# A change to a kernel

A Trainium2 kernel in raw Bass. Each change is traced through the code before it is run; then its result is given, and at the end why.

## The inputs

From the reference program:

~~~python
kernel_name = 'mk_decoder_postln_d2_seqx_r4_1d9c9b'
~~~

The reference program's inputs, by name, type and shape:

~~~text
x: float32 [4, 512, 256]
ctx_1024: float32 [4, 512, 256]
L0_attn_W_in: float32 [256, 256]
L0_attn_b_in: float32 [256]
L0_attn_W_lam: float32 [256, 256]
L0_attn_b_lam: float32 [256]
L0_attn_W_gate: float32 [256, 256]
L0_attn_b_gate: float32 [256]
L0_attn_W_out: float32 [256, 256]
L0_attn_b_out: float32 [256]
L0_attn_gamma: float32 [256]
L0_attn_beta: float32 [256]
L0_xattn_W_ih: float32 [1024, 512]
L0_xattn_W_hh: float32 [1024, 256]
L0_xattn_b_ih: float32 [1024]
L0_xattn_b_hh: float32 [1024]
L0_xattn_Wq: float32 [256, 256]
L0_xattn_Wout: float32 [256, 512]
L0_xattn_b_out: float32 [256]
L0_ffn_router_w: float32 [256, 8]
L0_ffn_router_b: float32 [8]
L0_ffn_we_gate: float32 [8, 256, 256]
L0_ffn_we_up: float32 [8, 256, 256]
L0_ffn_we_down: float32 [8, 256, 256]
L1_attn_x_r: float32 [256]
L1_attn_x_w: float32 [256]
L1_attn_x_k: float32 [256]
L1_attn_x_v: float32 [256]
L1_attn_x_a: float32 [256]
L1_attn_x_g: float32 [256]
L1_attn_k_k: float32 [256]
L1_attn_k_a: float32 [256]
L1_attn_r_k: float32 [16, 16]
L1_attn_W_r: float32 [256, 256]
L1_attn_W_k: float32 [256, 256]
L1_attn_W_v: float32 [256, 256]
L1_attn_W_o: float32 [256, 256]
L1_attn_w_lora_a: float32 [256, 64]
L1_attn_w_lora_b: float32 [64, 256]
L1_attn_w_lora_bias: float32 [256]
L1_attn_a_lora_a: float32 [256, 64]
L1_attn_a_lora_b: float32 [64, 256]
L1_attn_a_lora_bias: float32 [256]
L1_attn_g_lora_a: float32 [256, 128]
L1_attn_g_lora_b: float32 [128, 256]
L1_attn_g_lora_bias: float32 [256]
L1_attn_gn_weight: float32 [256]
L1_attn_gn_bias: float32 [256]
L1_xattn_Wq: float32 [256, 256]
L1_xattn_bq: float32 [256]
L1_xattn_Wk: float32 [256, 256]
L1_xattn_bk: float32 [256]
L1_xattn_Wv: float32 [256, 256]
L1_xattn_bv: float32 [256]
L1_ffn_gate_w: float32 [4, 256]
L1_ffn_eg: float32 [4, 688, 256]
L1_ffn_eu: float32 [4, 688, 256]
L1_ffn_ed: float32 [4, 256, 688]
L1_ffn_sg: float32 [688, 256]
L1_ffn_su: float32 [688, 256]
L1_ffn_sd: float32 [256, 688]
~~~

## The kernel

This version passes the check below. Parts that the changes do not touch are left out, as marked.

~~~python
import math
from contextlib import ExitStack
import numpy as np
import concourse.bass as bass
from concourse import mybir
F32 = mybir.dt.float32
F32R = mybir.dt.float32r
ALU = mybir.AluOpType
ACT = mybir.ActivationFunctionType
AX_X = mybir.AxisListType.X
AX_XY = mybir.AxisListType.XY
P = 128
BATCH, SEQ, DIM = 4, 512, 256
KC = DIM // P
TOK = BATCH * SEQ
NB = 512
BLOCKS = TOK // NB
QUARTERS = 4
STRIP = P // QUARTERS
SHIFT = BATCH
LN_EPS = 1e-5
class Scope:
    def __init__(self, nc):
        self.nc = nc
        self.stack = ExitStack()
        self.running = ExitStack()
        self.sems = []
# ... lines 28 to 42 left out
    def sb(self, name, shape, dtype=F32):
        return self.stack.enter_context(self.nc.sbuf_tensor(name, shape, dtype))
    def ps(self, name, shape):
        return self.stack.enter_context(self.nc.psum_tensor(name, shape, F32))
    def sem(self, name):
        self.sems.append(self.stack.enter_context(self.nc.semaphore(name)))
        return self.sems[-1]
    def block(self):
        return self.running.enter_context(self.nc.Block())
def over_chunks(ap, n=KC):
    return ap.unsqueeze(1).to_broadcast([ap.shape[0], n, ap.shape[1]])
class LayerNorm:
    def __init__(self, s, name, mean_ps, var_ps, width=NB):
# ... lines 56 to 59 left out
        self.y_ready = s.sem(f"{name}_y_ready")
# ... lines 61 to 66 left out
    def mean(self, pe, n, y, ones):
        pe.wait_ge(self.y_ready, n + 1)
        for k in range(KC):
            mm = pe.matmul(self.mean_ps, ones, y(k), start=(k == 0), stop=(k == KC - 1))
        mm.then_inc(self.mean_ready, 1)
    def deviation(self, dve, n, y):
        dve.wait_ge(self.mean_ready, n + 1)
        dve.tensor_tensor(self.d[:, :, :], y, over_chunks(self.mean_ps), ALU.subtract)\
           .then_inc(self.d_ready, 1)
    def squares(self, act, n):
        act.wait_ge(self.d_ready, n + 1)
        act.activation(self.sq[:, :, :], self.d[:, :, :], ACT.Square).then_inc(self.sq_ready, 1)
    def variance(self, pe, n, ones):
        pe.wait_ge(self.sq_ready, n + 1)
        for k in range(KC):
            mm = pe.matmul(self.var_ps, ones, self.sq[:, k, :], start=(k == 0), stop=(k == KC - 1))
        mm.then_inc(self.var_ready, 1)
    def root(self, act, n, eps):
        act.wait_ge(self.var_ready, n + 1)
        act.activation(self.rstd[:, :], self.var_ps, ACT.Sqrt, bias=eps).then_inc(self.std_ready, 1)
    def result(self, dve, n, out):
        dve.wait_ge(self.std_ready, n + 1)
        dve.reciprocal(self.rstd[:, :], self.rstd[:, :]).then_inc(self.rstd_ready, 1)
        dve.wait_ge(self.rstd_ready, n + 1)
        return dve.tensor_tensor(out, self.d[:, :, :], over_chunks(self.rstd[:, :]), ALU.mult)
# ... lines 92 to 98 left out
        gate = s.sb("rec_gate", [P, KC, NB])
# ... lines 100 to 105 left out
        gate_ps = s.ps("rec_gate_ps", [P, KC, NB])
# ... lines 107 to 111 left out
        loaded = s.sem("rec_loaded")
        proj_ready = {m: s.sem(f"rec_{m}_ready") for m in ("in", "gate", "lam")}
        kept = {m: s.sem(f"rec_{m}_kept") for m in ("in", "gate", "lam")}
# ... lines 115 to 120 left out
        LOADS = 10
# ... lines 122 to 139 left out
            def output(i):
                pe.wait_ge(hg_ready, i + 1)
                for o in range(KC):
                    for k in range(KC):
                        mm = pe.matmul(out_ps[:, o, :], w["out"][:, k, o * P:(o + 1) * P], hg[:, k, :],
                                       start=(k == 0), stop=(k == KC - 1))
                mm.then_inc(out_ready, 1)
# ... lines 147 to 247 left out
SRC = 512
# ... lines 249 to 251 left out
TILES = TOK // P
GATE_W = GATES * HID
HALF_W = 3 * STRIP
SPACE = 4
ROWS = SPACE * (BATCH - 1) + 1
PAD = SPACE
# ... lines 258 to 267 left out
def attention_lstm_phase(nc, d, g, next_weights):
    xg_dram = nc.dram_tensor("xg_rows", [XROWS, GATE_W], F32, kind="Internal").ap()
    with Scope(nc) as s:
# ... lines 271 to 275 left out
        ident = s.sb("lstm_ident", [P, P])
# ... lines 277 to 407 left out
        with Scope(nc) as q:
# ... lines 409 to 485 left out
            def _(sp):
                def load_x(t, u):
                    sp.dma_start(xg[0:BATCH, u, :], xg_dram[bass.ds(t * BATCH, BATCH), :]).then_inc(xg_loaded[u], 16)
# ... lines 489 to 495 stand in the diff
                        t = i * UNROLL + u
# ... lines 497 to 501 left out
            def _(pe):
# ... lines 503 to 722 left out
def norm_phase(nc, g, name, load=None, out=None):
    QT = NB // QUARTERS
    with Scope(nc) as s:
# ... lines 726 to 737 left out
        spread = s.sem(f"{name}_spread")
        x_done = s.sem(f"{name}_x_done")
# ... lines 740 to 784 left out
            def squares(i):
                act.wait_ge(d_ready, i + 1)
                act.activation(sq[:, i, :, :], d[:, i, :, :], ACT.Square).then_inc(sq_ready, 1)
# ... lines 788 to 794 left out
        def _(dve):
            def deviation(i):
                dve.wait_ge(mean_ready, i + 1)
                dve.tensor_tensor(d[:, i, :, :], x_cols(i), over_chunks(mean_ps[:, i, :]), ALU.subtract).then_inc(d_ready, 1)
            def result(i):
                dve.wait_ge(spread, i + 1)
                dve.tensor_tensor(x_cols(i), d[:, i, :, :], over_chunks(rstd_ps[:, i % 2, :]), ALU.mult).then_inc(x_done, 1)
# ... lines 802 to 809 left out
            result(BLOCKS - 1)
# ... lines 811 to 818 stand in the diff
        self.logits = s.sb(f"{name}_logits", [P, TB, E])
        self.expo = s.sb(f"{name}_expo", [P, TB, E])
        self.above = s.sb(f"{name}_above", [P, TB, E, E])
        self.same = s.sb(f"{name}_same", [P, TB, E, E])
        self.before = s.sb(f"{name}_before", [P, E, E])
# ... lines 824 to 830 stand in the diff
        self.logits_turned = s.sem(f"{name}_logits_turned")
# ... lines 832 to 836 left out
        self.weight_rows_ready = s.sem(f"{name}_weight_rows_ready")
        self.STEPS = 14 if softmax_first else 10
    def gpsimd(self, pool):
        pool.memset(self.before[:, :, :], 0.0).then_inc(self.filled, 1)
        pool.wait_ge(self.filled, 1)
        for e in range(1, self.n):
            ins = pool.memset(self.before[:, e, 0:e], 1.0)
        ins.then_inc(self.filled, 1)
    def sum_logits(self, pe, n, w, x):
        for k in range(KC):
            mm = pe.matmul(self.rows_ps, w[:, k, :], x(k), start=(k == 0), stop=(k == KC - 1))
        mm.then_inc(self.logit_rows_summed, 1)
    def turn_logits(self, pe, n, ident):
        pe.wait_ge(self.logit_rows_ready, n + 1)
        for c in range(TB):
            mm = pe.matmul(self.cols_ps[:, c, :], self.logit_rows[:, c * P:(c + 1) * P],
                           ident[0:self.n, 0:self.n], start=True, stop=True)
        mm.then_inc(self.logits_turned, 1)
    def turn_weights(self, pe, n, ident):
        pe.wait_ge(self.weights_ready, n + 1)
        for c in range(TB):
            mm = pe.matmul(self.rows_ps[:, c * P:(c + 1) * P], self.weights[:, c, :], ident, start=True, stop=True)
        mm.then_inc(self.weights_turned, 1)
# ... lines 860 to 870 stand in the diff
            at[0] += 1
            ins.then_inc(self.step, 1)
            dve.wait_ge(self.step, n * self.STEPS + at[0])
        def spread(ap):
            return ap.unsqueeze(2).to_broadcast([P, TB, E])
# ... lines 876 to 906 left out
    def __init__(self, name, routed, shared, inner, softmax_first):
        self.name, self.routed, self.softmax_first, self.inner = name, routed, softmax_first, inner
        self.order = [routed] * shared + list(range(routed))
        self.chunks = -(-inner // P)
        self.rows = -(-inner // self.chunks)
        self.last_rows = inner - (self.chunks - 1) * self.rows
    def rows_of(self, c):
        return self.rows if c < self.chunks - 1 else self.last_rows
class RawWeights:
    LOADS = 4
    def __init__(self, s, d, x):
        self.d, self.x = d, x
        self.gu = s.sb(f"{x.name}_raw_gu", [P, 2, 2, KC * x.inner])
        self.down = s.sb(f"{x.name}_raw_down", [P, 2, x.chunks * DIM])
        self.loaded = [s.sem(f"{x.name}_raw_loaded{n}") for n in range(2)]
    def load(self, sp, ei):
# ... lines 923 to 927 left out
        down = self.d[f"{x.name}_w_down"][e]
        kept = self.down[:, buf, :].rearrange("p (c n) -> p c n", c=x.chunks)
# ... lines 930 to 935 stand in the diff
    NP = 2 * IC
    HI, LO = range(2)
    with Scope(nc) as s:
        w_router = s.sb(f"{x.name}_w_router", [P, KC, E])
        b_router = s.sb(f"{x.name}_b_router", [E, 1])
        pick = s.sb(f"{x.name}_pick", [E, E, P])
        ident = s.sb(f"{x.name}_ident", [P, P])
        loaded = s.sem(f"{x.name}_loaded")
        LOADS = 4 if f"{x.name}_b_router" in d else 3
        def load(sp):
            sp.dma_start(w_router[:, :, :], d[f"{x.name}_w_router"]).then_inc(loaded, 16)
            sp.dma_start(pick[:, :, :], d["pick"][0:E, 0:E, :]).then_inc(loaded, 16)
            sp.dma_start(ident[:, :], d["ident"]).then_inc(loaded, 16)
            if LOADS == 4:
                sp.dma_start(b_router[:, :], d[f"{x.name}_b_router"]).then_inc(loaded, 16)
# ... lines 951 to 954 left out
        gu = s.sb(f"{x.name}_gu", [P, 2, NB])
        gu_in = s.sb(f"{x.name}_gu_in", [P, 2, 2, NB], F32R)
        spread = s.sb(f"{x.name}_spread", [P, NB])
        part = s.sb(f"{x.name}_part", [P, KC, NB])
        gate_ps = s.ps(f"{x.name}_gate_ps", [P, 2, NB])
        up_ps = s.ps(f"{x.name}_up_ps", [P, 2, NB])
        down_ps = s.ps(f"{x.name}_down_ps", [P, KC, NB])
        aux_ps = s.ps(f"{x.name}_aux_ps", [P, 2, NB])
# ... lines 963 to 968 left out
        gate_ready = s.sem(f"{x.name}_gate_ready")
        up_ready = s.sem(f"{x.name}_up_ready")
        silu_ready = s.sem(f"{x.name}_silu_ready")
        gu_ready = s.sem(f"{x.name}_gu_ready")
# ... lines 973 to 975 left out
        spread_ready = s.sem(f"{x.name}_spread_ready")
        down_ready = s.sem(f"{x.name}_down_ready")
        down_used = s.sem(f"{x.name}_down_used")
        x_done = s.sem(f"{x.name}_x_done")
        router = Router(s, f"{x.name}_router", E, x.softmax_first, aux_ps[0:E, 0, :],
                        aux_ps[:, 1, 0:TB * E].rearrange("p (c e) -> p c e", e=E))
# ... lines 982 to 986 left out
        def weighted(ei):
            return x.order[ei] < E
# ... lines 989 to 1198 left out
HEADS, HD = 16, 16
HALF = HD // 2
LORA = 64
LORA_G = 128
STEPS = P // BATCH
UNIT_KEY, DECAY, RECV, B_IN, KEY, VALUE = range(6)
VK_STEPS = 16
SA, OUT = range(2)
# ... lines 1207 to 1212 stand in the diff
    return ap.unsqueeze(2).to_broadcast([P, HEADS, HD])
# ... lines 1214 to 1221 stand in the diff
        wa_g = s.sb("rw_wa_g", [P, KC, LORA_G])
        wb = {m: s.sb(f"rw_wb_{m}", [n, DIM]) for m, n in (("w", LORA), ("a", LORA), ("g", LORA_G))}
        w_o = s.sb("rw_w_o", [P, KC, DIM])
        rows = s.sb("rw_rows", [P, 8, DIM])
        W_BIAS, A_BIAS, G_BIAS, K_K, K_A, R_K, GN_W, GN_B = range(8)
# ... lines 1227 to 1234 stand in the diff
            for m in "wa":
                sp.dma_start(wa[m][:, OWN, :, :], d[f"rw_wa_{m}"]).then_inc(loaded, 16)
            sp.dma_start(wa_g[:, :, :], d["rw_wa_g"]).then_inc(loaded, 16)
            for m in "wag":
                sp.dma_start(wb[m][:, :], d[f"rw_wb_{m}"]).then_inc(loaded, 16)
            sp.dma_start(w_o[:, :, :], d["rw_w_o"]).then_inc(loaded, 16)
# ... lines 1241 to 1247 stand in the diff
        lora_w = s.sb("rw_lora_w", [LORA, P])
        lora_a = s.sb("rw_lora_a", [LORA, P])
        lora_g = s.sb("rw_lora_g", [P, P])
        sig = s.sb("rw_sig", [P, 2, DIM])
        k = s.sb("rw_k", [P, DIM])
        kk = s.sb("rw_kk", [P, DIM])
# ... lines 1254 to 1259 left out
        gate = s.sb("rw_gate", [P, 2, DIM])
        bonus = s.sb("rw_bonus", [P, 2, DIM])
        sc = s.sb("rw_sc", [P, 2, SCAN_IN - 1, STEPS + 1, HD])
        sc_value = s.sb("rw_sc_value", [P, 2, STEPS, HALF])
        vk = s.sb("rw_vk", [P, VK_STEPS, HALF, HD])
        state = s.sb("rw_state", [P, 2, HALF, HD])
        terms = s.sb("rw_terms", [P, 3, HALF, HD])
        sums = s.sb("rw_sums", [P, 2, 2, HALF, STEPS])
        sab = s.sb("rw_sab", [P, HALF, HD])
        kept = s.sb("rw_kept", [P, HALF, HD])
        o = s.sb("rw_o", [P, DIM])
        mean = s.sb("rw_mean", [P, HEADS])
        dev = s.sb("rw_dev", [P, DIM])
        dev_sq = s.sb("rw_dev_sq", [P, DIM])
# ... lines 1274 to 1288 stand in the diff
        rkv_ready = s.sem("rw_rkv_ready")
# ... lines 1290 to 1293 left out
        g_ready = s.sem("rw_g_ready")
        zeroed = s.sem("rw_zeroed")
        sig_ready = s.sem("rw_sig_ready")
        decay_ready = s.sem("rw_decay_ready")
        rv_ready = s.sem("rw_rv_ready")
        kk_ready = s.sem("rw_kk_ready")
# ... lines 1300 to 1310 left out
        bonus_ready = s.sem("rw_bonus_ready")
        kv_turned = s.sem("rw_kv_turned")
        q_turned = s.sem("rw_q_turned")
        gate_ready = s.sem("rw_gate_ready")
        vk_ready = s.sem("rw_vk_ready")
        terms_ready = s.sem("rw_terms_ready")
        sums_ready = s.sem("rw_sums_ready")
        recv_carried = s.sem("rw_recv_carried")
        sab_ready = s.sem("rw_sab_ready")
        state_ready = s.sem("rw_state_ready")
# ... lines 1321 to 1329 left out
        affine = s.sem("rw_affine")
        gated_ready = s.sem("rw_gated_ready")
        gated_turned = s.sem("rw_gated_turned")
        o_col_ready = s.sem("rw_o_col_ready")
# ... lines 1334 to 1345 stand in the diff
        def by_batch(ap):
            return ap.rearrange("p k (b t) -> p k b t", b=BATCH)
        @block.tensor
        def _(pe):
            def sums(out, lhs, rhs):
                for part in (OWN, LAST):
                    for k in range(KC):
                        mm = pe.matmul(out, lhs(part, k), rhs(part, k), start=(part == OWN and k == 0),
                                       stop=(part == LAST and k == KC - 1))
# ... lines 1355 to 1409 stand in the diff
                act.activation(lora_w[:, :], col_ps[0:LORA, 2, :], ACT.Tanh).then_inc(inner_ready, 1)
                act.wait_ge(rkv_ready, m + 1)
                act.copy(q[:, RECV, :], rv_ps[:, 0, :])
                act.copy(q[:, VALUE, :], rv_ps[:, 1, :]).then_inc(rv_ready, 1)
# ... lines 1414 to 1419 stand in the diff
                act.activation(sig[:, :, :], wa_ps[:, :, :], ACT.Sigmoid).then_inc(sig_ready, 1)
                act.wait_ge(sig_ready, m + 1)
                act.mul(q[:, DECAY, :], sig[:, 0, :], math.exp(-0.5)).then_inc(decay_ready, 1)
            def project_norm(m):
                act.wait_ge(kk_floored, m + 1)
# ... lines 1425 to 1434 stand in the diff
                act.wait_ge(var_ready, c + 1)
                act.activation(var[:, :], var[:, :], ACT.Sqrt, scale=1.0 / HD, bias=g.eps[:, :]).then_inc(std_ready, 1)
# ... lines 1437 to 1461 stand in the diff
        def _(pool):
            def output_dev(c):
                pool.wait_ge(mean_ready, c + 1)
# ... lines 1465 to 1470 stand in the diff
                         (dev, dev, bonus[:, parity, :], ALU.add), (gated, dev, gate[:, parity, :], ALU.mult))
                for n, (out, a, b, op) in enumerate(steps):
                    ins = pool.tensor_tensor(out[:, :], a[:, :], b, op)
                    if n < len(steps) - 1:
                        ins.then_inc(affine, 1)
# ... lines 1476 to 1490 left out
            def project_unit_key(m):
                pool.wait_ge(kk_inverse, m + 1)
                pool.tensor_tensor(heads(q[:, UNIT_KEY, :]), heads(kk[:, :]), per_head(kk_norm[:, :]), ALU.mult).then_inc(unit_key_ready, 1)
                pool.wait_ge(unit_key_ready, m + 1)
                pool.tensor_tensor(q[:, B_IN, :], q[:, UNIT_KEY, :], sig[:, 1, :], ALU.mult).then_inc(b_in_ready, 1)
            def project_bonus(m, parity):
# ... lines 1497 to 1513 stand in the diff
            pool.wait_ge(w_mixed, 1)
# ... lines 1515 to 1521 stand in the diff
        def _(dve):
            def turn_blocks(parity, n):
                rows_of = q[:, n, :].rearrange("p (h j) -> p j h", j=HD).unsqueeze(2).to_broadcast([P, HD, 2, HEADS])
                late = 1 if n == RECV else 0
# ... lines 1526 to 1560 left out
            def output(t, c, parity):
# ... lines 1562 to 1568 left out
                elif t == 14:
                    dve.wait_ge(dev_sq_ready, c + 1)
                    dve.tensor_reduce(var[:, :], heads(dev_sq[:, :]), AX_X, ALU.add).then_inc(var_ready, 1)
# ... lines 1572 to 1574 left out
                elif t == 31:
# ... lines 1576 to 1607 stand in the diff
                dve.tensor_tensor(vk[:, :, :, :],
                                  sc_value[:, parity, steps, :].unsqueeze(3)
                                  .to_broadcast([P, VK_STEPS, HALF, HD]),
                                  each_row(sc[:, parity, KEY, steps, :]), ALU.mult).then_inc(vk_ready, 1)
            def last_sums():
                dve.wait_ge(state_ready, TILES * STEPS + 1)
                dve.tensor_tensor(terms[:, RECV, :, :], state[:, 0, :, :], each_row(sc[:, 1, RECV, STEPS, :]), ALU.mult)\
                   .then_inc(terms_ready, 1)
# ... lines 1616 to 1640 stand in the diff
QC = SEQ // P
SCALE = float(DIM) ** -0.5
def cross_attention_phase(nc, d, g, next_weights):
    with Scope(nc) as s:
        w = {m: s.sb(f"ca_w_{m}", [P, KC, DIM]) for m in ("q", "k", "v")}
        b = {m: s.sb(f"ca_b_{m}", [P, KC]) for m in ("q", "k", "v")}
        ident = s.sb("ca_ident", [P, P])
# ... lines 1648 to 1651 left out
        k_ = s.sb("ca_k", [P, KC, SRC])
# ... lines 1653 to 1657 left out
        loaded = s.sem("ca_loaded")
        LOADS = 8
        def load(sp):
            sp.dma_start(ctx_all[:, :, :], d["ctxT"]).then_inc(loaded, 16)
            for m in ("q", "k", "v"):
                sp.dma_start(w[m][:, :, :], d[f"ca_w_{m}"]).then_inc(loaded, 16)
                sp.dma_start(b[m][:, :], d[f"ca_b_{m}"]).then_inc(loaded, 16)
            sp.dma_start(ident[:, :], d["ident"]).then_inc(loaded, 16)
# ... lines 1666 to 1806 left out
MIXTURE0 = Experts("mix", routed=8, shared=0, inner=256, softmax_first=False)
# ... lines 1808 to 1810 left out
def decoder_program(nc, d):
    with Scope(nc) as s:
        g = Shared()
        g.xT = s.sb("xT", [P, KC, SHIFT + TOK])
        g.mean_mat = s.sb("mean_mat", [P, P])
        g.spread = s.sb("spread", [P, QUARTERS, P])
# ... lines 1817 to 1829 stand in the diff
            mixture_phase(nc, d, g, MIXTURE1, raw)
# ... lines 1831 to 1898 left out
    pick = np.zeros((most, most, P), np.float32)
    pick[np.arange(most), np.arange(most)] = 1
# ... lines 1901 to 1915 left out
~~~

## The check

Each version is built for the chip and then run in the instruction-level simulator with its race detector on. The run must end, and the outputs must be finite and agree with the reference within bounds. A version can fail by a data race, a semaphore race, a deadlock, NaN or inf, wrong values, a read of memory that it has not written, or a refusal by the build. The simulator fills memory that was never written with NaN and refuses most reads of bytes that still belong to an earlier tile.

## Change 1, to the kernel above

~~~diff
--- before.py
+++ after.py
@@ -489,7 +489,7 @@
                 sp.wait_ge(xg_zeroed, 1)
                 for u in range(UNROLL):
                     load_x(u, u)
-                for ei in range(2):
+                for ei in range(len(next_weights.x.order)):
                     next_weights.load(sp, ei)
                 with sp.Fori(0, SEQ // UNROLL) as i:
                     for u in range(UNROLL):
@@ -811,8 +811,9 @@
 TOP = 2
 TB = NB // P
 class Router:
-    def __init__(self, s, name, experts, softmax_first, rows_ps, cols_ps):
+    def __init__(self, s, name, experts, softmax_first, rows_ps, cols_ps, kept_blocks=BLOCKS):
         E = self.n = experts
+        self.kept_blocks = kept_blocks
         self.softmax_first = softmax_first
         self.rows_ps, self.cols_ps = rows_ps, cols_ps
         self.logit_rows = s.sb(f"{name}_logit_rows", [E, NB])
@@ -824,7 +825,7 @@
         self.rank = s.sb(f"{name}_rank", [P, TB, E])
         self.total = s.sb(f"{name}_total", [P, TB])
         self.weights = s.sb(f"{name}_weights", [P, TB, E])
-        self.weight_rows = s.sb(f"{name}_weight_rows", [E, TOK])
+        self.weight_rows = s.sb(f"{name}_weight_rows", [E, kept_blocks * NB])
         self.filled = s.sem(f"{name}_filled")
         self.logit_rows_summed = s.sem(f"{name}_logit_rows_summed")
         self.logit_rows_ready = s.sem(f"{name}_logit_rows_ready")
@@ -860,11 +861,16 @@
     def keep_logits(self, act, n, bias):
         act.wait_ge(self.logit_rows_summed, n + 1)
         act.activation(self.logit_rows[:, :], self.rows_ps, ACT.Identity, bias=bias).then_inc(self.logit_rows_ready, 1)
-    def keep_weights(self, act, n):
+    def keep_expo(self, act, n):
         act.wait_ge(self.shifted, n + 1)
         act.activation(self.expo[:, :, :], self.expo[:, :, :], ACT.Exp).then_inc(self.expo_ready, 1)
+    def keep_rows(self, act, n):
+        at = bass.ds(n * NB, NB) if self.kept_blocks == BLOCKS else slice(0, NB)
         act.wait_ge(self.weights_turned, n + 1)
-        act.copy(self.weight_rows[:, bass.ds(n * NB, NB)], self.rows_ps).then_inc(self.weight_rows_ready, 1)
+        act.copy(self.weight_rows[:, at], self.rows_ps).then_inc(self.weight_rows_ready, 1)
+    def keep_weights(self, act, n):
+        self.keep_expo(act, n)
+        self.keep_rows(act, n)
     def vector(self, dve, n):
         E, at = self.n, [0]
         def then(ins):
@@ -930,6 +936,23 @@
         sp.dma_start(kept[0:x.rows, 0:x.chunks - 1, :], down[0:full, :].rearrange("(c p) n -> p c n", p=x.rows))\
           .then_inc(self.loaded[buf], 16)
         sp.dma_start(kept[0:x.last_rows, x.chunks - 1, :], down[full:x.inner, :]).then_inc(self.loaded[buf], 16)
+class ResidentWeights:
+    LOADS = 3
+    def __init__(self, s, d, x):
+        assert x.last_rows == x.rows == P
+        self.d, self.x = d, x
+        self.gu = s.sb(f"{x.name}_gu", [P, len(x.order), 2, KC * x.inner])
+        self.down = s.sb(f"{x.name}_down", [P, len(x.order), x.chunks, DIM])
+        self.loaded = s.sem(f"{x.name}_weights_loaded")
+    def load(self, sp, ei):
+        x, e = self.x, self.x.order[ei]
+        for m, name in enumerate(("gate", "up")):
+            sp.dma_start(self.gu[:, ei, m, :].rearrange("p (k n) -> p k n", k=KC), self.d[f"{x.name}_w_{name}"][e])\
+              .then_inc(self.loaded, 16)
+        sp.dma_start(self.down[:, ei, :, :], self.d[f"{x.name}_w_down"][e].rearrange("(c p) n -> p c n", p=P))\
+          .then_inc(self.loaded, 16)
+    def all_loaded(self):
+        return 16 * self.LOADS * len(self.x.order)
 def mixture_phase(nc, d, g, x, raw):
     E, IC, INNER = x.routed, x.chunks, x.inner
     PAIRS = BLOCKS // 2
@@ -1207,6 +1230,7 @@
 SCAN_IN = 6
 MIXES = "rwkva"
 OWN, LAST = range(2)
+SLOTS = 4
 def heads(ap):
     return ap.rearrange("p (h j) -> p h j", j=HD)
 def per_head(ap):
@@ -1214,8 +1238,14 @@
 def each_row(ap):
     shape = list(ap.shape)
     return ap.unsqueeze(len(shape) - 1).to_broadcast([*shape[:-1], HALF, HD])
-def rwkv_phase(nc, d, g):
+def mixture_rwkv_phase(nc, d, g, x_, weights):
+    E, IC, INNER = x_.routed, x_.chunks, x_.inner
+    CHUNKS = IC * len(x_.order)
+    assert x_.order == list(range(E))
     with Scope(nc) as s:
+        w_router = s.sb("mix_w_router", [P, KC, E])
+        b_router = s.sb("mix_b_router", [E, 1])
+        pick = s.sb("mix_pick", [E, E, P])
         mix_w = s.sb("rw_mix_w", [P, len(MIXES), KC])
         w = {m: s.sb(f"rw_w_{m}", [P, 2, KC, DIM]) for m in ("r", "k", "v", "kk")}
         wa = {m: s.sb(f"rw_wa_{m}", [P, 2, KC, LORA]) for m in "wa"}
@@ -1227,8 +1257,11 @@
         less_k_a = s.sb("rw_less_k_a", [P, DIM])
         ident = s.sb("rw_ident", [P, P])
         loaded = s.sem("rw_loaded")
-        LOADS = 1 + 3 + 3 + 3 + 1 + 8 + 1
+        LOADS = 1 + 3 + 3 + 3 + 1 + 8 + 1 + 3
         def load(sp):
+            sp.dma_start(w_router[:, :, :], d["mix_w_router"]).then_inc(loaded, 16)
+            sp.dma_start(b_router[:, :], d["mix_b_router"]).then_inc(loaded, 16)
+            sp.dma_start(pick[:, :, :], d["pick"][0:E, 0:E, :]).then_inc(loaded, 16)
             sp.dma_start(mix_w[:, :, :], d["rw_mix_w"]).then_inc(loaded, 16)
             for m in "rkv":
                 sp.dma_start(w[m][:, OWN, :, :], d[f"rw_w_{m}"]).then_inc(loaded, 16)
@@ -1241,7 +1274,7 @@
             for n, m in enumerate(("w_bias", "a_bias", "g_bias", "k_k", "k_a", "r_k", "gn_w", "gn_b")):
                 sp.dma_start(rows[:, n, :], d[f"rw_{m}"].partition_broadcast(P)).then_inc(loaded, 16)
             sp.dma_start(ident[:, :], d["ident"]).then_inc(loaded, 16)
-        norm_phase(nc, g, "ln_mixture0", load)
+        norm_phase(nc, g, "mix_ln", load)
         first = s.sb("rw_first", [P, P])
         x_in = s.sb("rw_x_in", [P, 2, KC, P])
         r_col = s.sb("rw_r_col", [P, KC, P])
@@ -1274,15 +1307,35 @@
         var = s.sb("rw_var", [P, HEADS])
         gated = s.sb("rw_gated", [P, DIM])
         o_col = s.sb("rw_o_col", [P, KC, P])
-        rv_ps = s.ps("rw_rv_ps", [P, 2, DIM])
-        k_ps = s.ps("rw_k_ps", [P, 2, DIM])
-        wa_ps = s.ps("rw_wa_ps", [P, 2, DIM])
-        g_ps = s.ps("rw_g_ps", [P, NB])
-        col_ps = s.ps("rw_col_ps", [P, 4, P])
-        lg_ps = s.ps("rw_lg_ps", [P, NB])
-        o_col_ps = s.ps("rw_o_col_ps", [P, KC, P])
-        y_ps = s.ps("rw_y_ps", [P, KC, P])
+        gu = s.sb("mix_gated", [P, 2, NB])
+        gw = s.sb("mix_weighted", [P, 2, NB])
+        gate_ps = s.ps("mix_gate_ps", [P, NB])
+        up_ps = s.ps("mix_up_ps", [P, NB])
+        down_ps = s.ps("mix_down_ps", [P, KC, NB])
+        aux_ps = s.ps("mix_aux_ps", [P, NB])
+        bank_a = s.ps("rw_bank_a", [P, NB])
+        bank_b = s.ps("rw_bank_b", [P, 2, DIM])
+        bank_c = s.ps("rw_bank_c", [P, 2, DIM])
+        col_ps = bank_a[:, :].rearrange("p (a n) -> p a n", a=4)
+        o_col_ps = bank_a[:, 0:KC * P].rearrange("p (a n) -> p a n", a=KC)
+        y_ps = bank_a[:, KC * P:].rearrange("p (a n) -> p a n", a=KC)
+        lg_ps = bank_a
+        k_ps = wa_ps = bank_b
+        rv_ps = bank_c
+        g_ps = bank_c[:, 0, :]
+        router = Router(s, "mix_router", E, x_.softmax_first, aux_ps[0:E, :],
+                        aux_ps[:, 0:TB * E].rearrange("p (c e) -> p c e", e=E), kept_blocks=1)
+        ln = LayerNorm(s, "mix_out_ln", gate_ps[:, :], up_ps[:, :])
+        mix_gate_ready = s.sem("mix_gate_ready")
+        mix_up_ready = s.sem("mix_up_ready")
+        silu_ready = s.sem("mix_silu_ready")
+        gu_ready = s.sem("mix_gu_ready")
+        spread_ready = s.sem("mix_spread_ready")
+        gw_ready = s.sem("mix_gw_ready")
+        down_ready = s.sem("mix_down_ready")
+        ln_done = s.sem("mix_ln_done")
         w_step = s.sem("rw_w_step")
+        w_own = s.sem("rw_w_own")
         w_mixed = s.sem("rw_w_mixed")
         x_copied = s.sem("rw_x_copied")
         cols_ready = s.sem("rw_cols_ready")
@@ -1334,12 +1387,13 @@
         y_ready = s.sem("rw_y_ready")
         x_done = s.sem("rw_x_done")
         block = s.block()
-        def tiles(engine, tile):
-            tile(0, 0, True, False)
-            with engine.Fori(0, TILES // 2 - 1) as i:
-                for u in (1, 2):
-                    tile(2 * i + u, u % 2, True, True)
-            tile(TILES - 1, 1, False, True)
+        def token_block(i):
+            return g.xT[:, :, SHIFT + i * NB:SHIFT + (i + 1) * NB]
+        def side_by_side(scan_slot, mixture):
+            for c in range(TILES):
+                for t in range(STEPS):
+                    scan_slot(c, t, c + 1 < TILES, c > 0)
+                    next(mixture, None)
         def tokens(c, before=0):
             cols = g.xT[:, :, bass.ds(SHIFT * (1 - before) + c * P, P)]
             return cols.rearrange("p k (t b) -> p k b t", b=BATCH)
@@ -1355,55 +1409,134 @@
                 return mm
             def x(part, k):
                 return x_in[:, part, k, :]
-            def project(m):
+            def project_columns(m):
                 pe.wait_ge(x_copied, m + 1)
+                if m >= 3:
+                    pe.wait_ge(x_done, m - 2)
                 for o_ in range(KC):
                     sums(col_ps[:, o_, :], lambda part, k: w["r"][:, part, k, o_ * P:(o_ + 1) * P], x)
                 sums(col_ps[0:LORA, 2, :], lambda part, k: wa["w"][:, part, k, :], x)
                 sums(col_ps[0:LORA, 3, :], lambda part, k: wa["a"][:, part, k, :], x).then_inc(cols_ready, 1)
+                if m >= 1:
+                    pe.wait_ge(sig_ready, m)
+                    pe.wait_ge(gate_ready, m)
                 for ps, name in ((k_ps[:, 0, :], "k"), (k_ps[:, 1, :], "kk"), (rv_ps[:, 0, :], "r"), (rv_ps[:, 1, :], "v")):
                     mm = sums(ps, x, lambda part, k: w[name][:, part, k, :])
                 mm.then_inc(rkv_ready, 1)
+            def project_inner(m):
                 pe.wait_ge(inner_ready, m + 1)
                 for k in range(KC):
                     mm = pe.matmul(lg_ps[:, 0:P], wa_g[:, k, :], r_col[:, k, :], start=(k == 0), stop=(k == KC - 1))
                 mm.then_inc(lg_ready, 1)
+                pe.wait_ge(kk_ready, m + 1)
                 for n, (inner, m_) in enumerate(((lora_w, "w"), (lora_a, "a"))):
                     pe.matmul(wa_ps[:, n, :], first[:, :], rows[:, (W_BIAS, A_BIAS)[n], :], start=True, stop=False)
                     mm = pe.matmul(wa_ps[:, n, :], inner[:, :], wb[m_][:, :], start=False, stop=True)
                 mm.then_inc(outer_ready, 1)
+            def project_gate(m):
                 pe.wait_ge(lg_act, m + 1)
-                pe.matmul(g_ps[:, 0:DIM], first[:, :], rows[:, G_BIAS, :], start=True, stop=False)
-                pe.matmul(g_ps[:, 0:DIM], lora_g[:, :], wb["g"][:, :], start=False, stop=True).then_inc(g_ready, 1)
-            def output(c):
+                pe.wait_ge(rv_ready, m + 1)
+                pe.matmul(g_ps, first[:, :], rows[:, G_BIAS, :], start=True, stop=False)
+                pe.matmul(g_ps, lora_g[:, :], wb["g"][:, :], start=False, stop=True).then_inc(g_ready, 1)
+            def output_turn(c):
                 pe.wait_ge(gated_ready, c + 1)
                 for k in range(KC):
                     mm = pe.transpose(o_col_ps[:, k, :], gated[:, k * P:(k + 1) * P], ident[:, :])
                 mm.then_inc(gated_turned, 1)
+            def output(c):
                 pe.wait_ge(o_col_ready, c + 1)
                 for o_ in range(KC):
                     for k in range(KC):
                         mm = pe.matmul(y_ps[:, o_, :], w_o[:, k, o_ * P:(o_ + 1) * P], o_col[:, k, :],
                                        start=(k == 0), stop=(k == KC - 1))
                 mm.then_inc(y_ready, 1)
-            def tile(c, parity, has_next, has_last):
-                if has_next:
-                    pe.wait_ge(gate_ready, c + 1)
-                    project(c + 1)
-                if has_last:
+            def scan_slot(c, t, has_next, has_last):
+                if has_next and t == 0:
+                    project_columns(c + 1)
+                if has_next and t == 3:
+                    project_inner(c + 1)
+                if has_next and t == 5:
+                    project_gate(c + 1)
+                if has_last and t == 22:
+                    output_turn(c - 1)
+                if has_last and t == 25:
                     output(c - 1)
+            def mixture(blocks, slots):
+                def gate_up(i, n):
+                    gn = i * CHUNKS + n
+                    e, c = n // IC, n % IC
+                    if gn > 0:
+                        pe.wait_ge(silu_ready, gn)
+                    for k in range(KC):
+                        lo = k * INNER + c * P
+                        mm = pe.matmul(gate_ps[:, :], weights.gu[:, e, 0, lo:lo + P], token_block(i)[:, k, :],
+                                       start=(k == 0), stop=(k == KC - 1))
+                    mm.then_inc(mix_gate_ready, 1)
+                    if gn > 0:
+                        pe.wait_ge(gu_ready, gn)
+                    for k in range(KC):
+                        lo = k * INNER + c * P
+                        mm = pe.matmul(up_ps[:, :], weights.gu[:, e, 1, lo:lo + P], token_block(i)[:, k, :],
+                                       start=(k == 0), stop=(k == KC - 1))
+                    mm.then_inc(mix_up_ready, 1)
+                def spread(i, n):
+                    gn = i * CHUNKS + n
+                    if gn > 0:
+                        pe.wait_ge(gw_ready, gn)
+                    pe.matmul(aux_ps[:, :], pick[:, n // IC, :], router.weight_rows[:, :], start=True, stop=True)\
+                      .then_inc(spread_ready, 1)
+                def down(i, n):
+                    pe.wait_ge(gw_ready, i * CHUNKS + n + 1)
+                    for o_ in range(KC):
+                        mm = pe.matmul(down_ps[:, o_, :], weights.down[:, n // IC, n % IC, o_ * P:(o_ + 1) * P], gw[:, n % 2, :],
+                                       start=(n == 0), stop=(n == CHUNKS - 1))
+                    mm.then_inc(down_ready, 1)
+                for i in blocks:
+                    if i > 0:
+                        pe.wait_ge(ln_done, i)
+                        pe.wait_ge(gw_ready, i * CHUNKS)
+                    router.sum_logits(pe, i, w_router, lambda k: token_block(i)[:, k, :])
+                    gate_up(i, 0)
+                    yield from (None for _ in range(slots))
+                    router.turn_logits(pe, i, ident[:, :])
+                    yield from (None for _ in range(slots))
+                    router.turn_weights(pe, i, ident[:, :])
+                    pe.wait_ge(router.weight_rows_ready, i + 1)
+                    spread(i, 0)
+                    for n in range(1, CHUNKS):
+                        gate_up(i, n)
+                        if n % IC == 0:
+                            spread(i, n)
+                        down(i, n - 1)
+                        yield from (None for _ in range(slots))
+                    down(i, CHUNKS - 1)
+                    yield from (None for _ in range(slots))
+                    ln.mean(pe, i, lambda k: token_block(i)[:, k, :], g.mean_mat[:, :])
+                    yield from (None for _ in range(slots))
+                    ln.variance(pe, i, g.mean_mat[:, :])
+                    yield from (None for _ in range(slots))
             pe.wait_ge(loaded, 16 * LOADS)
+            pe.wait_ge(weights.loaded, weights.all_loaded())
+            for _ in mixture(range(0, 1), 1):
+                pass
             pe.wait_ge(zeroed, 2)
             pe.wait_ge(w_mixed, 1)
-            project(0)
-            tiles(pe, tile)
+            project_columns(0)
+            project_inner(0)
+            project_gate(0)
+            side_by_side(scan_slot, mixture(range(1, BLOCKS), SLOTS))
+            output_turn(TILES - 1)
             output(TILES - 1)
         @block.scalar
         def _(act):
             def copy_x(m):
+                act.wait_ge(ln_done, m // TB + 1)
                 act.copy(by_batch(x_in[:, LAST, :, :]), tokens(m, before=1))
                 act.copy(by_batch(x_in[:, OWN, :, :]), tokens(m)).then_inc(x_copied, 1)
             def project_products(m):
+                if m > 0:
+                    act.wait_ge(q_turned, m)
+                    act.wait_ge(bonus_ready, m)
                 act.wait_ge(cols_ready, m + 1)
                 act.copy(r_col[:, :, :], col_ps[:, 0:KC, :])
                 act.copy(lora_a[:, :], col_ps[0:LORA, 3, :])
@@ -1414,6 +1547,7 @@
                 act.activation(kk_sq[:, :], k_ps[:, 1, :], ACT.Square).then_inc(kk_sq_ready, 1)
                 act.copy(k[:, :], k_ps[:, 0, :])
                 act.copy(kk[:, :], k_ps[:, 1, :]).then_inc(kk_ready, 1)
+            def project_inner(m):
                 act.wait_ge(lg_ready, m + 1)
                 act.activation(lora_g[:, :], lg_ps[:, 0:P], ACT.Sigmoid).then_inc(lg_act, 1)
                 act.wait_ge(outer_ready, m + 1)
@@ -1425,10 +1559,11 @@
                 act.activation(kk_norm[:, :], kk_norm[:, :], ACT.Sqrt).then_inc(kk_norm_ready, 1)
             def project_gate(m, parity):
                 act.wait_ge(g_ready, m + 1)
-                act.copy(gate[:, parity, :], g_ps[:, 0:DIM]).then_inc(gate_ready, 1)
-            def output_square(c):
+                act.copy(gate[:, parity, :], g_ps).then_inc(gate_ready, 1)
+            def output_mean(c):
                 act.wait_ge(o_sum_ready, c + 1)
                 act.mul(mean[:, :], mean[:, :], 1.0 / HD).then_inc(mean_ready, 1)
+            def output_dev_square(c):
                 act.wait_ge(dev_ready, c + 1)
                 act.activation(dev_sq[:, :], dev[:, :], ACT.Square).then_inc(dev_sq_ready, 1)
             def output_std(c):
@@ -1437,25 +1572,58 @@
             def output_columns(c):
                 act.wait_ge(gated_turned, c + 1)
                 act.copy(o_col[:, :, :], o_col_ps[:, :, :]).then_inc(o_col_ready, 1)
-            def tile(c, parity, has_next, has_last):
-                if has_next:
+            def scan_slot(c, t, has_next, has_last):
+                if has_next and t == 0:
                     copy_x(c + 1)
-                    act.wait_ge(q_turned, c + 1)
-                    act.wait_ge(bonus_ready, c + 1)
+                if has_next and t == 1:
                     project_products(c + 1)
+                if has_next and t == 4:
+                    project_inner(c + 1)
+                if has_next and t == 8:
                     project_norm(c + 1)
-                if has_last:
-                    output_square(c - 1)
+                if has_last and t == 10:
+                    output_mean(c - 1)
+                if has_last and t == 12:
+                    output_dev_square(c - 1)
+                if has_last and t == 15:
                     output_std(c - 1)
+                if has_last and t == 24:
                     output_columns(c - 1)
-                if has_next:
-                    project_gate(c + 1, 1 - parity)
+                if has_next and t == 26:
+                    project_gate(c + 1, (c + 1) % 2)
+            def mixture(blocks, slots):
+                def silu(i, n):
+                    gn = i * CHUNKS + n
+                    act.wait_ge(mix_gate_ready, gn + 1)
+                    if gn >= 2:
+                        act.wait_ge(gw_ready, gn - 1)
+                    act.activation(gu[:, n % 2, :], gate_ps[:, :], ACT.Silu).then_inc(silu_ready, 1)
+                for i in blocks:
+                    router.keep_logits(act, i, b_router[:, :])
+                    silu(i, 0)
+                    yield from (None for _ in range(slots))
+                    router.keep_expo(act, i)
+                    yield from (None for _ in range(slots))
+                    router.keep_rows(act, i)
+                    for n in range(1, CHUNKS):
+                        silu(i, n)
+                        yield from (None for _ in range(slots))
+                    yield from (None for _ in range(slots))
+                    ln.squares(act, i)
+                    yield from (None for _ in range(slots))
+                    ln.root(act, i, g.eps[:, :])
+                    yield from (None for _ in range(slots))
+            act.wait_ge(loaded, 16 * LOADS)
+            for _ in mixture(range(0, 1), 1):
+                pass
             copy_x(0)
             project_products(0)
+            project_inner(0)
             project_norm(0)
             project_gate(0, 0)
-            tiles(act, tile)
-            output_square(TILES - 1)
+            side_by_side(scan_slot, mixture(range(1, BLOCKS), SLOTS))
+            output_mean(TILES - 1)
+            output_dev_square(TILES - 1)
             output_std(TILES - 1)
             output_columns(TILES - 1)
         @block.gpsimd
@@ -1465,6 +1633,7 @@
                 pool.tensor_tensor(heads(dev[:, :]), heads(o[:, :]), per_head(mean[:, :]), ALU.subtract).then_inc(dev_ready, 1)
             def output_gate(c, parity):
                 pool.wait_ge(std_inverse, c + 1)
+                pool.wait_ge(gate_ready, c + 1)
                 pool.tensor_tensor(heads(dev[:, :]), heads(dev[:, :]), per_head(var[:, :]), ALU.mult).then_inc(normed, 1)
                 pool.wait_ge(normed, c + 1)
                 steps = ((dev, dev, rows[:, GN_W, :], ALU.mult), (dev, dev, rows[:, GN_B, :], ALU.add),
@@ -1497,17 +1666,18 @@
                 pool.wait_ge(rk_summed, m + 1)
                 pool.tensor_tensor(heads(bonus[:, parity, :]), heads(q[:, VALUE, :]), per_head(rk_sum[:, :]), ALU.mult)\
                     .then_inc(bonus_ready, 1)
-            def tile(c, parity, has_next, has_last):
-                if has_next:
+            def scan_slot(c, t, has_next, has_last):
+                if has_next and t == 5:
                     project_key(c + 1)
-                if has_last:
+                if has_last and t == 10:
                     output_dev(c - 1)
-                if has_next:
+                if has_next and t == 11:
                     project_unit_key(c + 1)
-                if has_last:
-                    output_gate(c - 1, 1 - parity)
-                if has_next:
-                    project_bonus(c + 1, 1 - parity)
+                if has_last and t == 18:
+                    output_gate(c - 1, (c - 1) % 2)
+                if has_next and t == 19:
+                    project_bonus(c + 1, (c + 1) % 2)
+            router.gpsimd(pool)
             pool.memset(first[:, :], 0.0).then_inc(zeroed, 1)
             pool.wait_ge(zeroed, 1)
             pool.memset(first[0:1, :], 1.0).then_inc(zeroed, 1)
@@ -1515,7 +1685,7 @@
             project_key(0)
             project_unit_key(0)
             project_bonus(0, 0)
-            tiles(pool, tile)
+            side_by_side(scan_slot, iter(()))
             output_dev(TILES - 1)
             output_gate(TILES - 1, 1)
         @block.vector
@@ -1576,32 +1746,74 @@
                     dve.wait_ge(y_ready, c + 1)
                     x = tokens(c)
                     dve.tensor_tensor(x, x, by_batch(y_ps[:, :, :]), ALU.add).then_inc(x_done, 1)
-            def tile(c, parity, has_next, has_last):
-                dve.wait_ge(q_turned, c + 1)
-                dve.wait_ge(recv_carried, c + 1)
-                for t in range(STEPS):
-                    n = c * STEPS + t
-                    if has_next:
-                        project(t, c + 1, 1 - parity)
-                    if t % VK_STEPS == 0:
-                        values_keys(c, parity, t)
-                    before, after = state[:, t % 2, :, :], state[:, 1 - t % 2, :, :]
-                    dve.wait_ge(state_ready, n + 1)
-                    dve.tensor_tensor(terms[:, :, :, :], before.unsqueeze(1).to_broadcast([P, 3, HALF, HD]),
-                                      sc[:, parity, UNIT_KEY:RECV + 1, t, :].unsqueeze(2).to_broadcast([P, 3, HALF, HD]),
-                                      ALU.mult).then_inc(terms_ready, 1)
-                    at = sums[:, parity, :, :, t - 1] if t > 0 else sums[:, 1 - parity, :, :, STEPS - 1]
-                    dve.wait_ge(terms_ready, n + 1)
-                    dve.tensor_reduce(at, terms[:, 0:RECV + 1:RECV, :, :], AX_X, ALU.add).then_inc(sums_ready, 1)
-                    dve.wait_ge(vk_ready, 2 * c + t // VK_STEPS + 1)
-                    dve.tensor_tensor(kept[:, :, :], terms[:, DECAY, :, :], vk[:, t % VK_STEPS, :, :], ALU.add)
-                    dve.wait_ge(sums_ready, n + 1)
-                    dve.tensor_tensor(sab[:, :, :], at[:, SA, :].unsqueeze(2).to_broadcast([P, HALF, HD]),
-                                      each_row(sc[:, parity, B_IN, t, :]), ALU.mult).then_inc(sab_ready, 1)
-                    if has_last:
-                        output(t, c - 1, 1 - parity)
-                    dve.wait_ge(sab_ready, n + 1)
-                    dve.tensor_tensor(after, kept[:, :, :], sab[:, :, :], ALU.subtract).then_inc(state_ready, 1)
+            def scan_slot(c, t, has_next, has_last):
+                parity = c % 2
+                if t == 0:
+                    dve.wait_ge(q_turned, c + 1)
+                    dve.wait_ge(recv_carried, c + 1)
+                n = c * STEPS + t
+                if has_next:
+                    project(t, c + 1, 1 - parity)
+                if t % VK_STEPS == 0:
+                    values_keys(c, parity, t)
+                before, after = state[:, t % 2, :, :], state[:, 1 - t % 2, :, :]
+                dve.wait_ge(state_ready, n + 1)
+                dve.tensor_tensor(terms[:, :, :, :], before.unsqueeze(1).to_broadcast([P, 3, HALF, HD]),
+                                  sc[:, parity, UNIT_KEY:RECV + 1, t, :].unsqueeze(2).to_broadcast([P, 3, HALF, HD]),
+                                  ALU.mult).then_inc(terms_ready, 1)
+                at = sums[:, parity, :, :, t - 1] if t > 0 else sums[:, 1 - parity, :, :, STEPS - 1]
+                dve.wait_ge(terms_ready, n + 1)
+                dve.tensor_reduce(at, terms[:, 0:RECV + 1:RECV, :, :], AX_X, ALU.add).then_inc(sums_ready, 1)
+                dve.wait_ge(vk_ready, 2 * c + t // VK_STEPS + 1)
+                dve.tensor_tensor(kept[:, :, :], terms[:, DECAY, :, :], vk[:, t % VK_STEPS, :, :], ALU.add)
+                dve.wait_ge(sums_ready, n + 1)
+                dve.tensor_tensor(sab[:, :, :], at[:, SA, :].unsqueeze(2).to_broadcast([P, HALF, HD]),
+                                  each_row(sc[:, parity, B_IN, t, :]), ALU.mult).then_inc(sab_ready, 1)
+                if has_last:
+                    output(t, c - 1, 1 - parity)
+                dve.wait_ge(sab_ready, n + 1)
+                dve.tensor_tensor(after, kept[:, :, :], sab[:, :, :], ALU.subtract).then_inc(state_ready, 1)
+            def mixture(blocks, slots):
+                early, late = slots - slots // 2, slots // 2
+                def gated(i, n):
+                    gn = i * CHUNKS + n
+                    dve.wait_ge(silu_ready, gn + 1)
+                    dve.wait_ge(mix_up_ready, gn + 1)
+                    dve.tensor_tensor(gu[:, n % 2, :], gu[:, n % 2, :], up_ps[:, :], ALU.mult).then_inc(gu_ready, 1)
+                def weighted(i, n):
+                    gn = i * CHUNKS + n
+                    dve.wait_ge(spread_ready, gn // IC + 1)
+                    dve.wait_ge(gu_ready, gn + 1)
+                    if gn >= 2:
+                        dve.wait_ge(down_ready, gn - 1)
+                    dve.tensor_tensor(gw[:, n % 2, :], gu[:, n % 2, :], aux_ps[:, :], ALU.mult).then_inc(gw_ready, 1)
+                for i in blocks:
+                    x = token_block(i)
+                    yield from (None for _ in range(early))
+                    gated(i, 0)
+                    yield from (None for _ in range(late))
+                    yield from (None for _ in range(early))
+                    router.vector(dve, i)
+                    yield from (None for _ in range(late))
+                    for n in range(1, CHUNKS):
+                        yield from (None for _ in range(early))
+                        if n == 1:
+                            weighted(i, 0)
+                        gated(i, n)
+                        if late > 1:
+                            yield
+                        weighted(i, n)
+                        yield from (None for _ in range(late - 1 if late > 1 else late))
+                    yield from (None for _ in range(early))
+                    dve.wait_ge(down_ready, (i + 1) * CHUNKS)
+                    dve.tensor_tensor(x, down_ps[:, :, :], x, ALU.add).then_inc(ln.y_ready, 1)
+                    yield from (None for _ in range(late))
+                    yield from (None for _ in range(early))
+                    ln.deviation(dve, i, x)
+                    yield from (None for _ in range(late))
+                    yield from (None for _ in range(early))
+                    ln.result(dve, i, x).then_inc(ln_done, 1)
+                    yield from (None for _ in range(late))
             def values_keys(c, parity, t):
                 steps = slice(t, t + VK_STEPS)
                 dve.wait_ge(kv_turned, c + 1)
@@ -1616,25 +1828,30 @@
                 dve.wait_ge(terms_ready, TILES * STEPS + 1)
                 dve.tensor_reduce(sums[:, 1, OUT, :, STEPS - 1], terms[:, RECV, :, :], AX_X, ALU.add).then_inc(sums_ready, 1)
             dve.wait_ge(loaded, 16 * LOADS)
+            dve.wait_ge(router.filled, 2)
+            beside = mixture(range(0, 1), 1)
+            dve.tensor_scalar(less_k_a[:, :], rows[:, K_A, :], -1.0, 1.0, ALU.mult, ALU.add).then_inc(w_step, 1)
+            for _ in range(3):
+                next(beside, None)
             for n, name in enumerate(MIXES):
                 of = w[name] if name in w else wa[name]
                 for k_ in range(KC):
-                    dve.tensor_scalar(of[:, LAST, k_, :], of[:, OWN, k_, :], mix_w[:, n, k_:k_ + 1], None, ALU.mult)
-            dve.tensor_scalar(less_k_a[:, :], rows[:, K_A, :], -1.0, 1.0, ALU.mult, ALU.add).then_inc(w_step, 1)
-            dve.wait_ge(w_step, 1)
-            for name in MIXES:
-                of = w[name] if name in w else wa[name]
-                ins = dve.tensor_tensor(of[:, OWN, :, :], of[:, OWN, :, :], of[:, LAST, :, :], ALU.subtract)
-            ins.then_inc(w_step, 1)
-            dve.wait_ge(w_step, 2)
-            ins = dve.tensor_tensor(w["kk"][:, :, :, :].rearrange("p a k n -> p (a k) n"), w["k"][:, :, :, :].rearrange("p a k n -> p (a k) n"),
-                                    over_chunks(rows[:, K_K, :], 2 * KC), ALU.mult)
-            ins.then_inc(w_mixed, 1)
+                    dve.tensor_scalar(of[:, LAST, k_, :], of[:, OWN, k_, :], mix_w[:, n, k_:k_ + 1], None, ALU.mult)\
+                       .then_inc(w_step, 1)
+                next(beside, None)
+                dve.wait_ge(w_step, 1 + KC * (n + 1))
+                dve.tensor_tensor(of[:, OWN, :, :], of[:, OWN, :, :], of[:, LAST, :, :], ALU.subtract).then_inc(w_own, 1)
+                next(beside, None)
+            dve.wait_ge(w_own, len(MIXES))
+            dve.tensor_tensor(w["kk"][:, :, :, :].rearrange("p a k n -> p (a k) n"), w["k"][:, :, :, :].rearrange("p a k n -> p (a k) n"),
+                              over_chunks(rows[:, K_K, :], 2 * KC), ALU.mult).then_inc(w_mixed, 1)
+            for _ in beside:
+                pass
             dve.memset(sc[:, :, RECV, :, :], 0.0)
             dve.memset(state[:, 0, :, :], 0.0).then_inc(state_ready, 1)
             for t in range(STEPS):
                 project(t, 0, 0)
-            tiles(dve, tile)
+            side_by_side(scan_slot, mixture(range(1, BLOCKS), SLOTS))
             last_sums()
             for t in range(STEPS):
                 output(t, TILES - 1, 1)
@@ -1817,13 +2034,12 @@
         g.eps = s.sb("eps", [P, 1])
         g.consts = s.sem("consts")
         with Scope(nc) as m:
-            raw = RawWeights(m, d, MIXTURE0)
+            weights = ResidentWeights(m, d, MIXTURE0)
             with Scope(nc) as c:
                 g.ctxT = c.sb("ctxT", [P, KC, BATCH * SRC])
                 recurrence_phase(nc, d, g)
-                attention_lstm_phase(nc, d, g, raw)
-            mixture_phase(nc, d, g, MIXTURE0, raw)
-        rwkv_phase(nc, d, g)
+                attention_lstm_phase(nc, d, g, weights)
+            mixture_rwkv_phase(nc, d, g, MIXTURE0, weights)
         with Scope(nc) as m:
             raw = RawWeights(m, d, MIXTURE1)
             cross_attention_phase(nc, d, g, raw)
~~~

### Trace

1. Hunks in order.
   - The LSTM phase's `sp` loads every expert, not two.
   - `Router` gains `kept_blocks`, which shrinks `weight_rows`. `keep_weights` is split into `keep_expo` and `keep_rows`.
   - `ResidentWeights` is new.
   - `rwkv_phase` becomes `mixture_rwkv_phase`: three more loads, norm name `mix_ln`, new PSUM tiles with aliases, router, `LayerNorm` and semaphores.
   - `tiles` becomes `side_by_side`; PE, ACT, Pool and DVE get `scan_slot`, and all but Pool get a `mixture` generator.
   - Weight mixing is interleaved with block 0.
   - `decoder_program` calls the fused phase.

2. Space. Resident `gu` is 8·2·512·4 = 32 KiB and `down` is 8·2·256·4 = 16 KiB, 36 KiB above the old raw buffers. In the fused phase the large printed items are `xT` about 16 KiB, `w` 16, `sc` about 21, `rows` 8, `vk` 8, `gu` and `gw` 8 and the layer norm about 10, well under the limit. The LSTM phase's total cannot be formed because its lines are left out. PSUM: gate 1, up 1, down 2, aux 1, banks a, b, c 3, which is 8 banks exactly. `norm_phase` runs in its own scope before these allocations.

3. Loads. `LOADS = 3` per expert, 24 DMAs, and `all_loaded()` is 384, the full total, so no partial count is used. PE is the only reader and waits on it. `inner=256` gives rows 128 and 128, so the asserts hold. The phase count rises by three for three new DMAs. ACT now waits on `loaded` before reading `b_router`.

4. Aux bank. Rows, columns and spread now share one bank, so is an old reader alive at each write? `sum_logits` is followed by `keep_logits`; `turn_logits` waits on `logit_rows_ready`; `turn_weights` waits on `weights_ready`, after the DVE router; `spread(i, 0)` waits on `weight_rows_ready`. `spread(i, 2)` in block 0 waits on `gw_ready` 2, so weighted 0 and 1 have read. The next block waits on `gw_ready` 16i. Every handover is covered. The interior of `Router.vector` is left out.

5. Chunk pipeline, CHUNKS = 16.
   - Silu gn=2 waits on `gw_ready` 1, the reader of `gu[0]`.
   - Weighted gn=2 waits on `down_ready` 1, the reader of `gw[0]`.
   - Gate writes wait on `silu_ready`, up writes on `gu_ready`.
   - Spread counts are 8 per block, and gn//2+1 matches: gn=16 needs 9.
   - Last, gn=63 needs spread 32 and `down_ready` 62.
   - Each `down_ps` bank holds one open group, and the other banks' starts cannot clear its bits, since the Trainium skill's PSUM page limits a zero region to one bank.

6. Layer norm. The mean goes into `gate_ps` after `y_ready`, which follows `down_ready` 16(i+1) and therefore all silu reads. Variance overwrites `up_ps` after all gated reads. The next block's gate and up wait on `ln_done`, which follows both reads. `tensor_tensor(x, down_ps, x)` has one PSUM input, which is legal on VectorE.

7. Slot alignment. Each engine's generator has 20 segments of 4 slots per block: 80. Block 1 ends its result at slot 78, and `copy_x(4)` needs `ln_done` 2 at slot 96. Block 2 ends by 158 against 224, block 3 by 238 against 352. All three blocks fit in 512 slots.

8. Can program order deadlock?
   - PE at slot 8 runs `down(0)`, which needs weighted 0 on DVE at slot 10. Blocks start at 0, 80 and 160, so this is t = 8, 24, 8. At t = 24 PE's next scan work is `output` at 25, whose `y_ready` DVE wants only in the last step branch. DVE reaches t = 26 freely.
   - ACT at slot 4 waits on `shifted` from DVE at slot 6; ACT's next scan item is at t = 8, or 24 when the block starts at t = 16.
   - ACT `squares` at slot 72 waits on the deviation at slot 74; `project_norm` at t = 8 is already issued.
   - Some DVE `project` step numbers are left out; no printed line closes a cycle.

9. `bank_a` collisions. `project_columns(m)` for m ≥ 3 waits on `x_done` m−2: m=3 at c=2 waits on 1, so `y_ps` of tile 0 is read. For m=1 and m=2 no `y_ps` has yet been written: output(0) comes at c=1, t=25, after columns(2). `lg_ps` is written after `inner_ready`, whose activation follows ACT's other column reads in strict FIFO. `output_turn` at t=22 follows PE's own `lg_act` wait. At c=15 no column wait exists, but `gated_ready` 15 descends from DVE work in tile 15, behind the `y_ps` read of tile 13. The final turn is ordered the same way through tile 15's output work.

10. `bank_b` and `bank_c`. k/kk writes for m wait on `sig_ready` m, so the old `wa_ps` is read; `wa_ps` writes wait on `kk_ready` m+1. r/v writes wait on `gate_ready` m, and `g_ps` on `rv_ready` m+1. In `bank_b` the second group's start comes after the first group has stopped, so cleared bits cost nothing.

11. SBUF reuse in the scan. `copy_x(c+1)` follows ACT's wait on `g_ready` for tile c, so PE is done with `x_in`. `project_products(m)` keeps the `q_turned` and `bonus_ready` waits. `gate[(c+1)%2]` is rewritten at t=26, after the `gated_turned` wait at t=24, so Pool's read of that parity is over. Pool's added `gate_ready` c+1 counts tile c's gate, produced one tile earlier; for c=15 it is 16, produced at c=14. No cycle.

12. Token columns. Block 1 spans columns 516 to 1027. `copy_x(4)` with `before=1` reads 512 to 639, crossing into block 0's last four. Tile 3's output overwrites those only in tile 4, after `x_copied` and PE's dependent work. Mixture and scan updates otherwise touch different columns.

13. Weight mixing. `w_step` is 1 after `less_k_a`, then 3, 5, 7, 9, 11; the wait `1 + KC * (n + 1)` matches. The OWN update follows its LAST products, and kk waits on `w_own` 5. Block 0's 20 DVE yields are consumed by 3 + 10 + the drain. DVE waits on `router.filled` 2 before reading `before`.

14. Forecast. No printed access is unordered and no cycle appears. The riskiest new access is PE's rewrite of `bank_a` over `y_ps`, closed by `pe.wait_ge(x_done, m - 2)` and, at the tail, by `gated_ready`. What remains open is the LSTM phase's SBUF total and the unseen DVE step numbers. A pass is expected.

Verdict before the run: it passes the check (chance of passing: 79 in 100).

### Result

The version passed the check. It also gave the right result on a Trainium2 chip.

## Why change 1 passed

A near version failed with a data race:

~~~text
RaceCondition: Single-core race (core 0)
READ(rw_gate) without proper synchronization with prior op WRITE(rw_gate) which is Activation instruction #5783, but this READ is only synchronized with Activation instructions through #5781.
Prior Instruction I-3458 : ACT TensorCopy wait:S[rw_g_ready]>=3 out=[dt.float32@rw_gate_set:[[512, 128], [1, 256]]] in=[dt.float32@rw_bank_c_set:[[512, 128], [1, 256]]]  update:S[rw_gate_ready]++1
Current Instruction I-4118 :  PL TensorTensor wait:S[rw_affine]>=3 out=[dt.float32@rw_gated_set:[[256, 128], [1, 256]]] in=[dt.float32@rw_dev_set:[[256, 128], [1, 256]], dt.float32@rw_gate_set:[[512, 128], [1, 256]]] op=AluOpType.mult  update:S[rw_gated_ready]++1
~~~

From that version to this one:

~~~diff
--- before.py
+++ after.py
@@ -1588,8 +1588,8 @@
                 if has_last and t == 15:
                     output_std(c - 1)
-                if has_next and t == 20:
-                    project_gate(c + 1, (c + 1) % 2)
                 if has_last and t == 24:
                     output_columns(c - 1)
+                if has_next and t == 26:
+                    project_gate(c + 1, (c + 1) % 2)
             def mixture(blocks, slots):
                 def silu(i, n):
@@ -1634,4 +1634,5 @@
             def output_gate(c, parity):
                 pool.wait_ge(std_inverse, c + 1)
+                pool.wait_ge(gate_ready, c + 1)
                 pool.tensor_tensor(heads(dev[:, :]), heads(dev[:, :]), per_head(var[:, :]), ALU.mult).then_inc(normed, 1)
                 pool.wait_ge(normed, c + 1)
@@ -1673,8 +1674,8 @@
                 if has_next and t == 11:
                     project_unit_key(c + 1)
-                if has_next and t == 14:
-                    project_bonus(c + 1, (c + 1) % 2)
                 if has_last and t == 18:
                     output_gate(c - 1, (c - 1) % 2)
+                if has_next and t == 19:
+                    project_bonus(c + 1, (c + 1) % 2)
             router.gpsimd(pool)
             pool.memset(first[:, :], 0.0).then_inc(zeroed, 1)
~~~

The tight place is `gate`, which has two parity slots. In scan tile c, Pool's `output_gate(c - 1, (c - 1) % 2)` reads the slot that ACT's `project_gate(c + 1, (c + 1) % 2)` overwrites. ACT's own wait there is only `g_ready`, which does not follow Pool's read of that slot.

The near version issued that copy at `t == 20`. Its message names this pair: the copy waiting `rw_g_ready` >= 3 is `project_gate(2)`. The multiply waiting `rw_affine` >= 3 is the last step of `output_gate(0)`. Both use slot 0, and the newer write came before the older read.

At `t == 26` the copy follows `output_columns(c - 1)` on ACT's FIFO queue. Its `act.wait_ge(gated_turned, c + 1)`, with tile c - 1 passed in, requires PE's turn, which waited on `gated_ready`, so Pool's read is over. This rule comes from the code's semaphore chain plus the Trainium skill's PSUM page on ScalarE's strict FIFO queue.

The added `pool.wait_ge(gate_ready, c + 1)` asks only 1 for tile 0. It orders the read after its own write and could not hold back write 3.

The near version also issued `project_bonus(2)` at `t == 14`, before `output_gate(0)` read the same `bonus` slot. Tile 0 would likely have got tile 2's bonus; not run in isolation. Placing it at `t == 19` puts the overwrite after the read.

The trace in hindsight. The forecast was right. Step 11 decided it: `gate[(c+1)%2]` is rewritten at t=26, after the `gated_turned` wait at t=24. That is exactly the order the near version lacked. The trace did not examine the matching `bonus` slot, where `output_gate` at t=18 must precede `project_bonus` at t=19. Steps 2, 4 and 8 left open the LSTM phase's SBUF total, the interior of `Router.vector` and the unseen DVE step numbers. The pass settles that the build found space and that the simulated run ended without a race or deadlock.

To carry over. When engine work is spread over numbered slots around a two-slot buffer, check that each overwrite follows, through a semaphore chain, the other engine's read of the tile two earlier. A wait on the buffer's ready count proves only that the wanted write has come, not that the next one is held back.
